# A change to a kernel

A Trainium2 kernel in raw Bass. Each change is traced through the code before it is run; then its result is given, and at the end why.

## The kernel

This version passes the check below. Parts that the changes do not touch are left out, as marked.

~~~python
import concourse.bass as bass
from concourse import mybir
from contextlib import ExitStack
from math import comb as binomial
FP32 = mybir.dt.float32
F32R = mybir.dt.float32r
I32 = mybir.dt.int32
ALU = mybir.AluOpType
ACT = mybir.ActivationFunctionType
AX = mybir.AxisListType
P = 128
STEPS = 8
DT = 1.0 / STEPS
EPS = 1e-5
BABY = 3
LAG = 4
LOW_DVE = (0, 3, 4, 8, 15)
RING = 5
def build(nc, x, adj, alpha, w, d, fc_w, fc_b, router_w, w1, b1, w2, b2, comb_rows, out):
    B, N, D = x.shape
    E = router_w.shape[0]
    NT = N // P
    GB = 2
    GROUPS = B // GB
    T = NT * GB
    ITEMS = GB * E
    W = GB * D
    C = 2 * E
    V = 5 * E
    K = STEPS + 1
    assert D == P and K == BABY * BABY and N == 512
    ctx = ExitStack()
    with ctx:
        def sb(name, shape, dt=FP32):
            return ctx.enter_context(nc.sbuf_tensor(name, shape, dt))
        def sem(name):
            return ctx.enter_context(nc.semaphore(name))
        ident = sb("ident", [P, P])
        ident_dt = sb("ident_dt", [P, P])
        alpha_rows = sb("alpha_rows", [NT, P])
        rows = sb("rows", [E + 2 + E, P])
        cols = sb("cols", [P, NT + E + 2 + E])
        A_COL, B1_COL, D_COL, FB_COL, RT_COL = 0, NT, NT + E, NT + E + 1, NT + E + 2
        node = sb("node", [P, 6, NT])
        ones = sb("ones", [P, P], F32R)
        dclip = sb("dclip", [P, 1])
        w_raw = sb("w_raw", [P, 2, P])
        wT = sb("wT", [P, 2, P])
        LT = sb("LT", [P, BABY, 2, NT, N], F32R)
        M = sb("M", [P, 2, BABY, BABY, D], F32R)
        bias = sb("bias", [P, NT, BABY, D])
        w1s = sb("w1s", [P, 2, E, D], F32R)
        w2s = sb("w2s", [P, 2, E, D], F32R)
        b2s = sb("b2s", [GB * V, GB, D], F32R)
        rts = sb("rts", [P, C], F32R)
        rank_i = sb("rank_i", [P, T, E], I32)
        rank = sb("rank", [P, T, E])
        nhalf = sb("nhalf", [P, T])
        xn = sb("xn", [P, NT, GB, D])
        xg = sb("xg", [P, NT, GB, D])
        x0 = sb("x0", [P, NT, GB, D])
        x0s = sb("x0s", [P, 2, NT, GB, D], F32R)
        GT = sb("GT", [P, GB, BABY, 2, N], F32R)
        y1s = GT[:, 1].rearrange("p i s n -> p (i s n)")[:, 0:2 * T * D] \
            .rearrange("p (s t b c) -> p s t b c", s=2, t=NT, b=GB)
        Q = sb("Q", [P, BABY, NT, GB, D])
        y1 = Q[:, 2]
        x1 = Q[:, 0]
        w12_raw = Q[:, 0:2].rearrange("p k t b c -> p k (t b) c")
        Rp = Q[:, 2].rearrange("p t b c -> p (t b) c")
        scr = sb("scr", [P, 2, K, D])
        SK = scr[:, 0]
        crep = scr[:, 1]
        z = scr[:, 0, 0:T, :].rearrange("p (t b) c -> p t b c", b=GB)
        res = scr[:, 1, 0:T, :].rearrange("p (t b) c -> p t b c", b=GB)
        bn = sb("bn", [P, 2, T, 6])
        mv = sb("mv", [P, 2, 3, T])
        ve = sb("ve", [P, 2, T])
        rstd = sb("rstd", [P, 2, T])
        zT = sb("zT", [P, 2, GB, N], F32R)
        zT_next = sb("zT_next", [P, 2, N], F32R)
        rt = sb("rt", [P, 6, T, E])
        rm = sb("rm", [P, 10, T])
        cc = sb("cc", [P, T, 5, E])
        combT = sb("combT", [GB * V, N], F32R)
        comb_out = sb("comb_out", [GB * V, N])
        work = sb("work", [P, 5, N])
        hid = work[:, 0:2]
        scaled = work[:, 2:5]
        Lnat = work[:, 0:4]
        scs = sb("scs", [P, RING, 2, N], F32R)
        Lns = scs[:, 0:NT, :, :].rearrange("p r s n -> p s r n")
        y2s = scs[:, 0:NT].rearrange("p r s n -> p (r s n)")[:, 0:2 * T * D] \
            .rearrange("p (s t b c) -> p s t b c", s=2, t=NT, b=GB)
        yT = sb("yT", [P, N])
        outs = sb("outs", [P, GB, NT, D])
        b2_raw = yT[0:GB * V, :].rearrange("p (s b c) -> p s b c", s=2, c=D)
        b2_high = outs[0:GB * V, 0, 0:GB, :]
        v2_diag = outs[:, 1]
        def rep(i):
            if i % E < 6:
                return GT[:, i // E].rearrange("p i s n -> p (i s) n")[:, i % E, :].bitcast(FP32)
            return Q[:, 1 + i // E].rearrange("p t b c -> p (t b c)").rearrange("p (r n) -> p r n", n=N)[:, i % E - 6, :]
        bank = [ctx.enter_context(nc.psum_tensor(f"bank{i}", [P, 512], FP32)) for i in range(8)]
        rows_in, alpha_in, w_in, fc_in, w12_in, b2_in = (
            sem(n) for n in ("rows_in", "alpha_in", "w_in", "fc_in", "w12_in", "b2_in"))
        adj_in = [sem(f"adj_in{t}") for t in range(NT)]
        adj_scaled = sem("adj_scaled")
        pool_const, pool_own = sem("pool_const"), sem("pool_own")
        rows_t, w_t, cols_ready, sig_exp = sem("rows_t"), sem("w_t"), sem("cols_ready"), sem("sig_exp")
        node_ready = sem("node_ready")
        set_own = sem("set_own")
        lnat_ready, lnat_hi, lnat_lo = sem("lnat_ready"), sem("lnat_hi"), sem("lnat_lo")
        wt_ready, weff_mm = sem("wt_ready"), sem("weff_mm")
        pow_mm, pow_ready = sem("pow_mm"), sem("pow_ready")
        lt_mm, lt_hi, lt_lo = sem("lt_mm"), sem("lt_hi"), sem("lt_lo")
        fr_mm, crep_mm, crep_ready = sem("fr_mm"), sem("crep_mm"), sem("crep_ready")
        m_sum, m_hi, m_lo = sem("m_sum"), sem("m_hi"), sem("m_lo")
        ones_ready, v2_mm, v2_read = sem("ones_ready"), sem("v2_mm"), sem("v2_read")
        wsp_hi, wsp_lo = sem("wsp_hi"), sem("wsp_lo")
        small_ready, b2_zero = sem("small_ready"), sem("b2_zero")
        x_in = [sem(f"x_in{b}") for b in range(GB)]
        xg_copied = sem("xg_copied")
        ln_own = [sem("ln1_own"), sem("ln2_own")]
        ln_ve = [sem("ln1_ve"), sem("ln2_ve")]
        ln_rstd = [sem("ln1_rstd"), sem("ln2_rstd")]
        x0_ready = sem("x0_ready")
        x0_hi, x0_lo = sem("x0_hi"), sem("x0_lo")
        x0t_mm, x0t_hi, x0t_lo = sem("x0t_mm"), sem("x0t_hi"), sem("x0t_lo")
        gt_mm, gt_hi, gt_lo = sem("gt_mm"), sem("gt_hi"), sem("gt_lo")
        q_mm, q_ready = sem("q_mm"), sem("q_ready")
        y2_hi, y2_lo = sem("y2_hi"), sem("y2_lo")
        y1_mm, y1_add = sem("y1_mm"), sem("y1_add")
        y1_hi, y1_lo = sem("y1_hi"), sem("y1_lo")
        xq_ready = sem("xq_ready")
        h8_mm, x1_add = sem("h8_mm"), sem("x1_add")
        z_ready, res_ready = sem("z_ready"), sem("res_ready")
        zt_mm, zt_hi, zt_lo = sem("zt_mm"), sem("zt_hi"), sem("zt_lo")
        zt_moved = sem("zt_moved")
        lg_mm, rt_own, rt_pre, rt_exp, comb_ready = (sem(n) for n in ("lg_mm", "rt_own", "rt_pre", "rt_exp", "comb_ready"))
        ct_mm, ct_copied, ct_high = sem("ct_mm"), sem("ct_copied"), sem("ct_high")
        comb_stored = sem("comb_stored")
        rep_in = [sem(f"rep_in{k}") for k in range(5)]
        up_mm, gelu_done, sc_ready = sem("up_mm"), sem("gelu_done"), sem("sc_ready")
        sc_hi, down_mm = sem("sc_hi"), sem("down_mm")
        sc_lo_pool, sc_lo_dve = sem("sc_lo_pool"), sem("sc_lo_dve")
        yt_copied, ot_mm = sem("yt_copied"), sem("ot_mm")
        out_add = sem("out_add")
        out_stored = sem("out_stored")
        LN_OWN = T + 2
        RT_OWN = 23
        GT_BANK = [2, 3, 0, 1]
        Y1_BANK = [2, 3, 0, 1]
        H8_BANK = [4, 5, 6, 7]
        REP_ITEMS = [0, 2, 6, 8, 14]
        Z_ITEM = 11
        UP_BANK, SUM_BANK = [4, 5, 6], [0, 1]
        X0_BANK, X0_SETUP = [0, 5], [6, 7]
        CREP_BANK, FR_BANK, V2_BANK = [1, 2, 3], [2, 0, 7], 2
        ZT_BANK, OT_BANK, LG_BANK, CT_BANK = [7, 3], [2, 6], 7, 7
        x_v = x.rearrange("(g b) (t p) c -> g b p t c", b=GB, p=P)
        out_v = out.rearrange("(g b) (t p) c -> g b p t c", b=GB, p=P)
        def of_group(v, g, b):
            return v[bass.ds(g, 1), b, :, :, :].rearrange("o p t c -> p (o t) c")
        def q_tile(i):
            return (i // 2) % GB, 2 * (i // 4) + i % 2
        def zt_part(s, b):
            return zT_next[:, s, :] if b == GB - 1 else zT[:, s, b, :]
        def wait_low(engine, h, i):
            by_dve = sum(k <= i for k in LOW_DVE)
            if i in LOW_DVE:
                engine.wait_ge(sc_lo_dve, len(LOW_DVE) * h + by_dve)
            else:
                engine.wait_ge(sc_lo_pool, (ITEMS - len(LOW_DVE)) * h + i + 1 - by_dve)
        block = ctx.enter_context(nc.Block())
        @block.sync
        def _(sp):
# ... lines 178 to 180 left out
            def load_x(g):
                for b in range(GB):
                    sp.dma_start(xn[:, :, b, :], of_group(x_v, g, b)).then_inc(x_in[b], 16)
            def next_x(g):
                sp.wait_ge(x0_ready, g)
                sp.wait_ge(xg_copied, g)
                load_x(g)
            def store(h):
                for b in range(GB):
                    sp.wait_ge(out_add, 1 + GB * h + b + 1)
                    sp.dma_start(of_group(out_v, h, b), outs[:, b, :, :]).then_inc(out_stored, 16)
            load_x(0)
            for t in range(NT):
                sp.dma_start(Lnat[:, t, :], adj[t * P:(t + 1) * P, :]).then_inc(adj_in[t], 16)
            sp.dma_start(w_raw[:, 0, :], w).then_inc(w_in, 16)
            for k, src in ((D_COL, d), (FB_COL, fc_b)):
                sp.dma_start(rows[k - NT:k - NT + 1, :], src.rearrange("(o p) -> o p", o=1)).then_inc(rows_in, 16)
            for k, src in ((B1_COL, b1), (RT_COL, router_w)):
                sp.dma_start(rows[k - NT:k - NT + E, :], src).then_inc(rows_in, 16)
            sp.dma_start(w_raw[:, 1, :], fc_w).then_inc(fc_in, 16)
            sp.dma_start(w12_raw[:, 0], w1.rearrange("e c f -> c e f")).then_inc(w12_in, 16)
            sp.dma_start(w12_raw[:, 1], w2.rearrange("e f c -> f e c")).then_inc(w12_in, 16)
# ... lines 203 to 207 left out
            def replicate(h, k, count, b, e):
                first = rep(b * E + e)
                dst = bass.AP(first.tensor, first.offset, [list(first.ap[0]), [N, count], [1, N]])
                src = comb_rows[bass.ds(h, 1), b, e:e + count, :].rearrange("o e n -> (o e) n").partition_broadcast(P)
                sp.dma_start(dst, src).then_inc(rep_in[k], 16)
            def expert_weights(h, g=None):
                sp.wait_ge(ct_copied, h + 1)
                for b in range(GB):
                    sp.dma_start(comb_rows[bass.ds(h, 1), b, :, :].rearrange("o e n -> (o e) n"),
                                 comb_out[b * V + 4 * E:(b + 1) * V, :]).then_inc(comb_stored, 16)
                if g is not None:
                    sp.wait_ge(q_ready, T * g + T)
                else:
                    sp.wait_ge(sc_ready, ITEMS * h)
                sp.wait_ge(comb_stored, 32 * h + 32)
                replicate(h, 0, 2, 0, 0)
                replicate(h, 1, 4, 0, 2)
                if g is not None:
                    sp.wait_ge(y1_add, NT * g + NT)
                replicate(h, 2, 2, 0, 6)
                if g is not None:
                    sp.wait_ge(h8_mm, NT * g + NT)
                replicate(h, 3, 6, 1, 0)
# ... lines 231 to 244 left out
        def _(pool):
            nc.gpsimd.memset(ident[:, :], 0.0).then_inc(pool_own, 1)
            pool.wait_ge(pool_own, 1)
            nc.gpsimd.affine_select(out=ident[:, :], in_=ident[:, :], compare_op=ALU.not_equal, fill=1.0,
                                    base=0, pattern=[[-1, P]], channel_multiplier=1).then_inc(pool_const, 1)
            nc.gpsimd.iota(rank_i[:, :, :], pattern=[[0, T], [-1, E]], base=E, channel_multiplier=0)
# ... lines 251 to 254 left out
            def inverse_root(n, g):
                pool.wait_ge(ln_ve[n], g + 1)
                nc.gpsimd.tensor_tensor(rstd[:, n, :], ve[:, n, :], nhalf[:, :], ALU.pow).then_inc(ln_rstd[n], 1)
            def low_x0(g):
                for b in range(GB):
                    pool.wait_ge(x0_hi, GB * g + b + 1)
                    nc.gpsimd.tensor_tensor(x0s[:, 1, :, b], x0[:, :, b], x0s[:, 0, :, b].bitcast(FP32),
                                            ALU.subtract).then_inc(x0_lo, 1)
            def item_low(h, i):
                pool.wait_ge(sc_hi, ITEMS * h + i + 1)
                nc.gpsimd.tensor_tensor(scs[:, i % RING, 1, :], scaled[:, i % 3, :],
                                        scs[:, i % RING, 0, :].bitcast(FP32), ALU.subtract).then_inc(sc_lo_pool, 1)
            def residual(h):
                pool.wait_ge(z_ready, h + 1)
                pool.wait_ge(out_add, 1 + GB * h)
                nc.gpsimd.tensor_tensor(res, x1, z, ALU.add).then_inc(res_ready, 1)
# ... lines 271 to 277 left out
            def iteration(g, first=False, final=False):
# ... lines 279 to 287 left out
                if first:
                    inverse_root(1, g)
                else:
                    for i in range(ITEMS):
                        if i not in LOW_DVE:
                            item_low(g - 1, i)
                        if i == 2:
# ... lines 295 to 299 left out
            residual(GROUPS - 1)
            for i in range(ITEMS):
                if i not in LOW_DVE:
                    item_low(GROUPS - 1, i)
        @block.scalar
        def _(act):
            def high(dst, src):
                return nc.scalar.activation(dst, src, ACT.Copy)
            act.wait_ge(cols_ready, 1)
            nc.scalar.activation(node[:, 0, :], cols[:, A_COL:A_COL + NT], ACT.Exp, scale=-1.0).then_inc(sig_exp, 1)
            def high_x0(g):
                act.wait_ge(x0_ready, g + 1)
                for b in range(GB):
                    high(x0s[:, 0, :, b], x0[:, :, b]).then_inc(x0_hi, 1)
            def copy_x(g):
                act.wait_ge(x0_ready, g + 1)
                if not (isinstance(g, int) and g == 0):
                    act.wait_ge(xq_ready, g)
                high(xg[:, :, :, :], xn[:, :, :, :]).then_inc(xg_copied, 1)
            def high_x0t(g, banks=X0_BANK):
                for b in range(GB):
                    act.wait_ge(x0t_mm, GB * g + b + 1)
                    high(GT[:, b, 0, 0, :], bank[banks[b]][:, :]).then_inc(x0t_hi, 1)
            def high_gt(g, k, turn):
                act.wait_ge(gt_mm, 2 * GB * g + turn + 1)
                high(GT[:, k // 2, 1 + k % 2, 0, :], bank[GT_BANK[k]][:, :]).then_inc(gt_hi, 1)
            def high_lt(k, tiles=range(NT)):
                for a in tiles:
                    act.wait_ge(lt_mm, NT * k + a + 1)
                    high(LT[:, k, 0, a, :], bank[4 + a][:, :]).then_inc(lt_hi, 1)
# ... lines 330 to 349 left out
            act.wait_ge(m_sum, BABY)
            high(M[:, 0], SK.rearrange("p (j i) c -> p j i c", i=BABY)).then_inc(m_hi, 1)
            high_lt(2)
            def copy_sum(h, b):
                act.wait_ge(down_mm, ITEMS * h + E * (b + 1))
                if b:
                    act.wait_ge(ot_mm, GB * h + b)
                high(yT[:, :], bank[SUM_BANK[b]][:, :]).then_inc(yt_copied, 1)
            def high_z(g, b):
                act.wait_ge(zt_mm, GB * g + b + 1)
                high(zt_part(0, b), bank[ZT_BANK[b]][:, :]).then_inc(zt_hi, 1)
            def route_exp(h):
                act.wait_ge(rt_pre, h + 1)
                nc.scalar.activation(rt[:, 1], rt[:, 0], ACT.Exp).then_inc(rt_exp, 1)
            def move_zt(h):
                act.wait_ge(zt_lo, GB * h + GB)
                high(zT[:, :, GB - 1, :], zT_next[:, :, :]).then_inc(zt_moved, 1)
            def copy_comb(h):
                act.wait_ge(ct_mm, h + 1)
                if not (isinstance(h, int) and h == 0):
                    act.wait_ge(comb_stored, 32 * h)
                high(comb_out[:, :], bank[CT_BANK][0:GB * V, :]).then_inc(ct_copied, 1)
                high(combT[:, :], bank[CT_BANK][0:GB * V, :]).then_inc(ct_high, 1)
            def item_high(h, i):
                act.wait_ge(sc_ready, ITEMS * h + i + 1)
                if i >= RING:
                    act.wait_ge(down_mm, ITEMS * h + i - RING + 1)
                high(scs[:, i % RING, 0, :], scaled[:, i % 3, :]).then_inc(sc_hi, 1)
            def experts(h, g=None, more=False):
                for i in range(ITEMS):
                    act.wait_ge(up_mm, ITEMS * h + i + 1)
                    if i >= 2:
                        act.wait_ge(sc_ready, ITEMS * h + i - 1)
                    e = i % E
                    nc.scalar.activation(hid[:, i % 2, :], bank[UP_BANK[i % 3]][:, :], ACT.Gelu,
                                         bias=cols[:, B1_COL + e:B1_COL + e + 1]).then_inc(gelu_done, 1)
                    if i >= 1:
                        item_high(h, i - 1)
                    if i == Z_ITEM + 1 and g is not None:
                        high_z(g, 0)
                    if i == Z_ITEM + 2:
                        if g is not None:
                            high_z(g, 1)
                        copy_sum(h, 0)
                item_high(h, ITEMS - 1)
                if g is not None:
                    route_exp(g)
                if more:
                    high_x0t(g + 1)
                copy_sum(h, 1)
            def iteration(g, first=False, final=False):
# ... lines 401 to 415 left out
                if first:
# ... lines 417 to 422 left out
                    route_exp(g)
                else:
                    experts(g - 1, g, not final)
                    if not final:
# ... lines 427 to 436 left out
        def _(dve):
            v = nc.vector
            def low(dst, src, hi):
                return v.tensor_tensor(dst, src, hi.bitcast(FP32), ALU.subtract)
            def ln_stats(n, g, src, t):
                v.bn_stats(bn[:, n, t, :], src[:, t // GB, t % GB, :]).then_inc(ln_own[n], 1)
            def ln_var(n, g):
# ... lines 444 to 448 left out
                dve.wait_ge(ln_own[n], LN_OWN * g + T + 1)
                v.tensor_tensor(mv[:, n, 1, :], mv[:, n, 1, :], mv[:, n, 1, :], ALU.mult)
                v.tensor_scalar(mv[:, n, 0, :], mv[:, n, 0, :], 0.5, None, ALU.mult)
                v.tensor_scalar(mv[:, n, 2, :], mv[:, n, 2, :], 1.0 / D, EPS, ALU.mult, ALU.add).then_inc(ln_own[n], 1)
                dve.wait_ge(ln_own[n], LN_OWN * g + T + 2)
                v.scalar_tensor_tensor(out=ve[:, n, :], in0=mv[:, n, 1, :], scalar=0.25, in1=mv[:, n, 2, :],
                                       op0=ALU.mult, op1=ALU.add).then_inc(ln_ve[n], 1)
            def ln_scale(n, dst, src, t):
                return v.tensor_scalar(dst[:, t // GB, t % GB, :], src[:, t // GB, t % GB, :],
                                       mv[:, n, 0, t:t + 1], rstd[:, n, t:t + 1], ALU.subtract, ALU.mult)
            def norm_x_stats(g, b):
                dve.wait_ge(x_in[b], 16 * g + 16)
                for t in range(NT):
                    ln_stats(0, g, xn, t * GB + b)
            def norm_x_scale(g, part, parts):
                if part == 0:
                    dve.wait_ge(ln_rstd[0], g + 1)
                for t in range(T * part // parts, T * (part + 1) // parts):
                    last = ln_scale(0, x0, xn, t)
                if part == parts - 1:
                    last.then_inc(x0_ready, 1)
            own = [0]
            def step(ins):
                own[0] += 1
                ins.then_inc(set_own, 1)
                dve.wait_ge(set_own, own[0])
            def low_lt(k, tiles=range(NT)):
                for a in tiles:
                    dve.wait_ge(lt_hi, NT * k + a + 1)
                    low(LT[:, k, 1, a, :], bank[4 + a][:, :], LT[:, k, 0, a, :]).then_inc(lt_lo, 1)
            def low_x0t(g, b, banks=X0_BANK):
                dve.wait_ge(x0t_hi, GB * g + b + 1)
                low(GT[:, b, 0, 1, :], bank[banks[b]][:, :], GT[:, b, 0, 0, :]).then_inc(x0t_lo, 1)
            def low_gt(g, k, turn):
                dve.wait_ge(gt_hi, 2 * GB * g + turn + 1)
                low(GT[:, k // 2, 1 + k % 2, 1, :], bank[GT_BANK[k]][:, :],
                    GT[:, k // 2, 1 + k % 2, 0, :]).then_inc(gt_lo, 1)
            def power_out(n, first, count, src):
                dve.wait_ge(pow_mm, n)
                v.tensor_copy(Rp[:, first - 1:first - 1 + count, :],
                              src[:, 0:count * P].rearrange("p (k c) -> p k c", c=P)).then_inc(pow_ready, 1)
            dve.wait_ge(rows_t, 1)
            v.tensor_copy(cols[:, 0:NT], bank[0][:, 0:NT]).then_inc(cols_ready, 1)
            dve.wait_ge(sig_exp, 1)
            step(v.tensor_scalar(node[:, 1, :], node[:, 0, :], 1.0, None, ALU.add))
            step(v.reciprocal(node[:, 2, :], node[:, 1, :]))
            v.tensor_scalar(node[:, 3, :], node[:, 2, :], DT * 0.5, None, ALU.mult).then_inc(node_ready, 1)
            step(v.tensor_scalar(node[:, 0, :], node[:, 2, :], -DT * 0.5, 1.0 - DT, ALU.mult, ALU.add))
            for b in range(GB):
                norm_x_stats(0, b)
            ln_var(0, 0)
            dve.wait_ge(pool_const, 1)
            def diagonal(t):
                dve.wait_ge(adj_scaled, t + 1)
                diag = Lnat[:, t, t * P:(t + 1) * P]
                v.scalar_tensor_tensor(out=diag, in0=ident[:, :], scalar=node[:, 0, t:t + 1],
                                       in1=diag, op0=ALU.mult, op1=ALU.add).then_inc(lnat_ready, 1)
            for t in range(NT):
                diagonal(t)
            norm_x_scale(0, 0, 1)
            low_lt(0, [0])
            for b in range(GB):
                dve.wait_ge(x0_hi, b + 1)
                low(x0s[:, 1, :, b], x0[:, :, b], x0s[:, 0, :, b]).then_inc(x0_lo, 1)
                low_lt(0, [b + 1])
            low_lt(0, range(GB + 1, NT))
            dve.wait_ge(rows_t, 2)
            dve.wait_ge(w_t, 1)
            v.tensor_copy(cols[:, NT:], bank[1][:, 2 * P:2 * P + E + 2 + E]).then_inc(cols_ready, 1)
            dve.wait_ge(cols_ready, 2)
            step(v.tensor_scalar(dclip[:, :], cols[:, D_COL:D_COL + 1], 0.0, 1.0, ALU.max, ALU.min))
            v.tensor_copy(wT[:, 0, :], bank[1][:, 0:P])
            v.tensor_scalar(wT[:, 1, :], bank[1][:, 0:P], dclip[:, :], None, ALU.mult).then_inc(wt_ready, 1)
            v.tensor_scalar(ident_dt[:, :], ident[:, :], DT, None, ALU.mult)
            v.tensor_scalar(ones[:, :], ident[:, :], 0.0, 1.0, ALU.mult, ALU.add).then_inc(ones_ready, 1)
            dve.wait_ge(weff_mm, 1)
            v.tensor_scalar(Rp[:, 0, :], bank[1][:, P:2 * P], DT, None, ALU.mult).then_inc(pow_ready, 1)
            low_gt(0, 0, 0)
            low_gt(0, 2, 1)
            power_out(1, 2, 1, bank[3])
            for b in range(GB):
                low_x0t(0, b, X0_SETUP)
            step(v.tensor_reduce(node[:, 4, :], Lnat, AX.X, ALU.add))
            power_out(2, 3, 2, bank[3])
            low_lt(1, [0])
            power_out(3, 5, 4, bank[1])
            def sum_powers(i):
                for k in range(STEPS - i):
                    last = v.scalar_tensor_tensor(out=SK[:, k, :], in0=Rp[:, i - 1, :], scalar=DT * binomial(k + i, i),
                                                  in1=ident_dt[:, :] if i == 1 else SK[:, k, :],
                                                  op0=ALU.mult, op1=ALU.add)
                step(last)
            dve.wait_ge(pow_ready, 4)
            sum_powers(1)
            low_lt(1, [1])
            sum_powers(2)
            low_lt(1, [2])
            for c in range(BABY):
                dve.wait_ge(crep_mm, c + 1)
                for r in range(BABY):
                    k = STEPS - (BABY * c + r)
                    last = v.tensor_scalar(crep[:, k, :], bank[CREP_BANK[c]][:, r * D:(r + 1) * D],
                                           float(binomial(STEPS, k)), None, ALU.mult)
                last.then_inc(crep_ready, 1)
            sum_powers(3)
            low_lt(1, [3])
            for i in range(4, STEPS):
                sum_powers(i)
            step(v.tensor_copy(rts[:, 0:E], cols[:, RT_COL:RT_COL + E]))
            low(rts[:, E:C], cols[:, RT_COL:RT_COL + E], rts[:, 0:E])
            dve.wait_ge(b2_in, 16 * 4 * GB)
            step(v.tensor_copy(b2_high.bitcast(F32R), b2_raw[:, 1]))
            step(v.tensor_tensor(b2_high, b2_raw[:, 1], b2_high, ALU.subtract))
            step(v.tensor_copy(b2s[:, :, :], b2_raw[:, 0]))
            v.tensor_tensor(b2s[:, :, :], b2s[:, :, :].bitcast(FP32), b2_high, ALU.add).then_inc(small_ready, 1)
            for c in range(BABY):
                dve.wait_ge(fr_mm, c + 1)
                for r in range(BABY):
                    k = STEPS - (BABY * c + r)
                    src = bank[FR_BANK[c]][:, r * D:(r + 1) * D]
                    if k == STEPS:
                        last = v.tensor_copy(SK[:, k, :], src)
                    else:
                        last = v.scalar_tensor_tensor(out=SK[:, k, :], in0=src, scalar=float(binomial(STEPS, k)),
                                                      in1=ident_dt[:, :] if k == STEPS - 1 else SK[:, k, :],
                                                      op0=ALU.mult, op1=ALU.add)
                last.then_inc(m_sum, 1)
                if c > 0:
                    low_gt(0, 2 * c - 1, 1 + c)
            dve.wait_ge(m_hi, 1)
            low(M[:, 1], SK.rearrange("p (j i) c -> p j i c", i=BABY), M[:, 0]).then_inc(m_lo, 1)
            low_lt(2, [0])
            def bias_term(i):
                cj = crep.rearrange("p (j i) c -> p j i c", i=BABY)
                for t in range(NT):
                    last = v.scalar_tensor_tensor(out=bias[:, t], in0=cj[:, :, i, :], scalar=node[:, 3 + i, t:t + 1],
                                                  in1=cj[:, :, 0, :] if i == 1 else bias[:, t],
                                                  op0=ALU.mult, op1=ALU.add)
                step(last)
            dve.wait_ge(crep_ready, BABY)
            bias_term(1)
            dve.wait_ge(v2_mm, 1)
            v.tensor_tensor(v2_diag, bank[V2_BANK][:, :].rearrange("p (t c) -> p t c", c=P),
                            ident[:, :].unsqueeze(1).to_broadcast([P, NT, P]), ALU.mult).then_inc(v2_read, 1)
            dve.wait_ge(v2_read, 1)
            step(v.tensor_reduce(node[:, 5, :], v2_diag, AX.X, ALU.add))
            bias_term(2)
            low_lt(2, range(1, NT))
            def route(h):
                def per_token(k):
                    return rm[:, k, :].unsqueeze(2).to_broadcast([P, T, E])
                def twice(a):
                    return a.unsqueeze(2).to_broadcast([P, T, 2, E])
                def largest(prob, k):
                    return [
                        lambda: v.tensor_reduce(rm[:, k, :], prob, AX.X, ALU.max),
                        lambda: v.tensor_tensor(rt[:, 5], prob, per_token(k), ALU.is_equal),
                        lambda: v.tensor_tensor(rt[:, 5], rt[:, 5], rank[:, :, :], ALU.mult),
                        lambda: v.tensor_reduce(rm[:, 9, :], rt[:, 5], AX.X, ALU.max),
                    ]
                lg = bank[LG_BANK][:, 0:T * C].rearrange("p (t s e) -> p t e s", s=2, e=E)
                before_exp = [
                    lambda: v.tensor_reduce(rt[:, 2], lg, AX.X, ALU.add),
                    lambda: v.tensor_reduce(rm[:, 0, :], rt[:, 2], AX.X, ALU.max),
                ]
                after_exp = [
                    lambda: v.tensor_reduce(rm[:, 1, :], rt[:, 1], AX.X, ALU.add),
                    lambda: v.reciprocal(rm[:, 2, :], rm[:, 1, :]),
                    lambda: v.tensor_tensor(rt[:, 0], rt[:, 1], per_token(2), ALU.mult),
                    *largest(rt[:, 0], 3),
                    lambda: v.tensor_tensor(rt[:, 3], rt[:, 5], per_token(9), ALU.is_equal),
                    lambda: v.scalar_tensor_tensor(out=rt[:, 2], in0=rt[:, 3], scalar=-2.0, in1=rt[:, 0],
                                                   op0=ALU.mult, op1=ALU.add),
                    *largest(rt[:, 2], 4),
                    lambda: v.tensor_tensor(rt[:, 4], rt[:, 5], per_token(9), ALU.is_equal),
                    lambda: v.tensor_tensor(rt[:, 3], rt[:, 3], rt[:, 4], ALU.add),
                    lambda: v.tensor_tensor(rm[:, 5, :], rm[:, 3, :], rm[:, 4, :], ALU.add),
                    lambda: v.tensor_scalar(rm[:, 6, :], rm[:, 5, :], 1e-12, None, ALU.max),
                    lambda: v.reciprocal(rm[:, 7, :], rm[:, 6, :]),
                    lambda: v.tensor_tensor(rt[:, 5], rt[:, 3], rt[:, 0], ALU.mult),
                    lambda: v.tensor_tensor(rt[:, 4], rt[:, 5], per_token(7), ALU.mult),
                    lambda: v.tensor_copy(cc[:, :, 0:4:2, :].bitcast(F32R), twice(rt[:, 4])),
                ]
                assert len(before_exp) + len(after_exp) == RT_OWN, len(before_exp) + len(after_exp)
                def step(n):
                    (before_exp + after_exp)[n]().then_inc(rt_own, 1)
                    dve.wait_ge(rt_own, RT_OWN * h + n + 1)
                def start():
                    dve.wait_ge(lg_mm, h + 1)
                    for n in range(len(before_exp)):
                        step(n)
                    v.tensor_tensor(rt[:, 0], rt[:, 2], per_token(0), ALU.subtract).then_inc(rt_pre, 1)
                def go_on(part, parts=4):
                    if part == 0:
                        dve.wait_ge(rt_exp, h + 1)
                    n, m = len(before_exp), len(after_exp)
                    for k in range(n + m * part // parts, n + m * (part + 1) // parts):
                        step(k)
                    if part == parts - 1:
                        v.tensor_copy(cc[:, :, 4, :], rt[:, 4])
                        v.tensor_tensor(cc[:, :, 1:4:2, :], twice(rt[:, 4]), cc[:, :, 0:4:2, :],
                                        ALU.subtract).then_inc(comb_ready, 1)
                return start, go_on
            def low_z(g, b):
                dve.wait_ge(zt_hi, GB * g + b + 1)
                low(zt_part(1, b), bank[ZT_BANK[b]][:, :], zt_part(0, b)).then_inc(zt_lo, 1)
            def add_out(h, b):
                dve.wait_ge(ot_mm, GB * h + b + 1)
                dve.wait_ge(res_ready, h + 1)
                dve.wait_ge(out_stored, 1 + 32 * h)
                v.tensor_tensor(outs[:, b, :, :], bank[OT_BANK[b]][:, :].rearrange("p (t c) -> p t c", c=D),
                                res[:, :, b, :], ALU.add).then_inc(out_add, 1)
            def scale_item(h, i):
                dve.wait_ge(gelu_done, ITEMS * h + i + 1)
                if i in REP_ITEMS:
                    dve.wait_ge(rep_in[REP_ITEMS.index(i)], 16 * h + 16)
                if i >= 3:
                    wait_low(dve, h, i - 3)
                v.tensor_tensor(scaled[:, i % 3, :], hid[:, i % 2, :], rep(i),
                                ALU.mult).then_inc(sc_ready, 1)
            def item_low(h, i):
                dve.wait_ge(sc_hi, ITEMS * h + i + 1)
                low(scs[:, i % RING, 1, :], scaled[:, i % 3, :], scs[:, i % RING, 0, :]).then_inc(sc_lo_dve, 1)
            def norm_x1(g, part):
                if part in (1, 2):
# ... lines 674 to 679 left out
                elif 6 <= part < 9:
# ... lines 681 to 684 left out
                    if part == 8:
                        last.then_inc(z_ready, 1)
            def experts(h, g=None, more=False):
                for i in range(ITEMS):
                    scale_item(h, i)
                    if i - 1 in LOW_DVE:
                        item_low(h, i - 1)
                    if g is not None:
                        norm_x1(g, i)
                    if i in (Z_ITEM + 1, Z_ITEM + 2) and g is not None:
                        low_z(g, i - Z_ITEM - 1)
                if ITEMS - 1 in LOW_DVE:
                    item_low(h, ITEMS - 1)
                add_out(h, 0)
                if g is not None:
                    route_start, route_on = route(g)
                    route_start()
                if more:
# ... lines 703 to 705 left out
                    low_gt(g + 1, 0, 0)
                elif g is not None:
                    for part in range(4):
                        route_on(part)
# ... lines 710 to 714 left out
            def iteration(g, first=False, final=False):
# ... lines 716 to 721 left out
                def low_y2(p):
                    dve.wait_ge(y2_hi, 2 * g + p + 1)
                    low(y2s[:, 1, 2 * p:2 * p + 2], Q[:, 2, 2 * p:2 * p + 2],
                        y2s[:, 0, 2 * p:2 * p + 2]).then_inc(y2_lo, 1)
                if first:
                    dve.wait_ge(wsp_lo, 2)
                else:
                    dve.wait_ge(res_ready, g)
                for i in range(T):
# ... lines 731 to 743 left out
                def low_y1(t):
                    dve.wait_ge(y1_hi, NT * g + t + 1)
                    low(y1s[:, 1, t], y1[:, t], y1s[:, 0, t]).then_inc(y1_lo, 1)
# ... lines 747 to 764 left out
                if first:
# ... lines 766 to 778 left out
                    route_on(1)
                else:
                    experts(g - 1, g, not final)
            iteration(0, first=True)
# ... lines 783 to 787 left out
        def _(pe):
            def mm3(dst, wh, wl, xh, xl, start, stop):
                pe.matmul(dst, wh, xh, start=start, stop=False)
                pe.matmul(dst, wh, xl, start=False, stop=False)
                return pe.matmul(dst, wl, xh, start=False, stop=stop)
            def nodes_product_tile(k, t):
                b, pw = k // 2, k % 2
                last = mm3(bank[GT_BANK[k]][:, :], x0s[:, 0, t, b, :], x0s[:, 1, t, b, :],
                           LT[:, pw, 0, t, :], LT[:, pw, 1, t, :], t == 0, t == NT - 1)
                if t == NT - 1:
                    last.then_inc(gt_mm, 1)
            def nodes_product(k):
                for t in range(NT):
                    nodes_product_tile(k, t)
            def transpose_x0(b, banks=X0_BANK):
                for t in range(NT):
                    last = pe.transpose(bank[banks[b]][:, t * P:(t + 1) * P], x0[:, t, b, :], ident[:, :])
                last.then_inc(x0t_mm, 1)
            def times_powers(dst, left, c):
                first = BABY * c
                if first == 0:
                    pe.matmul(dst[:, 0:D], left, ident[:, :], start=True, stop=True)
                    first = 1
                return pe.matmul(dst[:, (first - BABY * c) * D:BABY * D], left, Rp[:, first - 1:BABY * (c + 1) - 1, :],
                                 start=True, stop=True)
            def power_tile(k, a):
                for t in range(NT):
                    c = slice(a * P, (a + 1) * P)
                    last = mm3(bank[4 + a][:, :], Lns[:, 0, t, c], Lns[:, 1, t, c],
                               LT[:, k - 1, 0, t, :], LT[:, k - 1, 1, t, :], t == 0, t == NT - 1)
                last.then_inc(lt_mm, 1)
            pe.wait_ge(pool_const, 1)
            pe.wait_ge(alpha_in, 16)
            pe.transpose(bank[0][:, 0:NT], alpha_rows[:, :], ident[0:NT, 0:NT]).then_inc(rows_t, 1)
            for t in range(NT):
                pe.wait_ge(lnat_ready, t + 1)
                for a in range(NT):
                    last = pe.transpose(bank[4 + a][:, t * P:(t + 1) * P], Lnat[:, t, a * P:(a + 1) * P], ident[:, :])
                    if t == NT - 1:
                        last.then_inc(lt_mm, 1)
# ... lines 828 to 832 left out
            R = E + 2 + E
            pe.transpose(bank[1][:, 2 * P:2 * P + R], rows[:, :], ident[0:R, 0:R]).then_inc(rows_t, 1)
            pe.wait_ge(w_in, 16)
            pe.transpose(bank[1][:, 0:P], w_raw[:, 0, :], ident[:, :]).then_inc(w_t, 1)
            pe.wait_ge(x0_lo, GB)
            nodes_product(2)
            pe.wait_ge(wt_ready, 1)
            pe.matmul(bank[1][:, P:2 * P], wT[:, 1, :], wT[:, 0, :], start=True, stop=True).then_inc(weff_mm, 1)
            for b in range(GB):
                transpose_x0(b, X0_SETUP)
# ... lines 843 to 858 left out
            def feature_powers(c):
                times_powers(bank[FR_BANK[c]], w_raw[:, 1, :], c).then_inc(fr_mm, 1)
            pe.wait_ge(fc_in, 16)
            pe.wait_ge(crep_ready, 2)
# ... lines 863 to 882 left out
            def horner(src, banks, done, ready, parts):
                for tiles, count in parts:
                    pe.wait_ge(ready, count)
                    for t in range(NT):
                        yield tiles, t
                        for m in tiles:
                            c = slice(t * P, (t + 1) * P)
                            last = mm3(bank[banks[t]][:, 0:W], LT[:, 2, 0, m, c], LT[:, 2, 1, m, c],
                                       src[:, 0, m], src[:, 1, m], m == 0, m == NT - 1)
                        if tiles[-1] == NT - 1:
                            last.then_inc(done, 1)
            def logits(h):
                pe.wait_ge(zt_lo, GB * h + GB)
                for t in range(T):
                    for s in range(2):
                        c = slice((t // GB) * P, (t // GB + 1) * P)
                        last = pe.matmul(bank[LG_BANK][:, t * C:(t + 1) * C], zt_part(s, t % GB)[:, c], rts[:, :],
                                         start=(s == 0), stop=(s == 1))
                last.then_inc(lg_mm, 1)
            def transpose_comb(h):
                pe.wait_ge(comb_ready, h + 1)
                for t in range(NT):
                    last = pe.transpose(bank[CT_BANK][0:GB * V, t * P:(t + 1) * P],
                                        cc[:, t * GB:(t + 1) * GB, :, :].rearrange("p b k e -> p (b k e)"), ident[:, :])
                last.then_inc(ct_mm, 1)
            def transpose_z(g, b):
                pe.wait_ge(z_ready, g + 1)
                for t in range(NT):
                    last = pe.transpose(bank[ZT_BANK[b]][:, t * P:(t + 1) * P], z[:, t, b, :], ident[:, :])
                last.then_inc(zt_mm, 1)
            def transpose_out(h, b):
                pe.wait_ge(yt_copied, GB * h + b + 1)
                for t in range(NT):
                    last = pe.transpose(bank[OT_BANK[b]][:, t * P:(t + 1) * P], yT[:, t * P:(t + 1) * P], ident[:, :])
                last.then_inc(ot_mm, 1)
            def experts(h, g=None, more=False):
                for s in range(ITEMS + LAG):
                    if s < ITEMS:
                        b, e = s // E, s % E
                        if s >= 3:
                            pe.wait_ge(gelu_done, ITEMS * h + s - 2)
                        elif g is not None:
                            pe.wait_ge(x1_add, NT * g + s + 1)
                        elif UP_BANK[s] in OT_BANK:
                            pe.wait_ge(out_add, 1 + GB * h)
                        if s == E:
                            pe.wait_ge(zt_moved, h + 1)
                        mm3(bank[UP_BANK[s % 3]][:, :], w1s[:, 0, e, :], w1s[:, 1, e, :],
                            zT[:, 0, b, :], zT[:, 1, b, :], True, True).then_inc(up_mm, 1)
                        if e == LAG - 1:
                            pe.matmul(bank[SUM_BANK[b]][:, :], b2s[:, b, :], combT[:, :], start=True, stop=False)
                    if s == Z_ITEM and g is not None:
                        transpose_z(g, 0)
                    if s == Z_ITEM + 1 and g is not None:
                        transpose_z(g, 1)
                    if s == ITEMS - 1 and g is not None:
                        logits(g)
                    if s == ITEMS and more:
                        pe.wait_ge(x0_ready, g + 2)
                        transpose_x0(0)
                    if s == ITEMS + 1 and more:
                        pe.wait_ge(gelu_done, ITEMS * h + ITEMS - 2)
                        transpose_x0(1)
                    i = s - LAG
                    if i >= 0:
                        b, e = i // E, i % E
                        wait_low(pe, h, i)
                        mm3(bank[SUM_BANK[b]][:, :], w2s[:, 0, e, :], w2s[:, 1, e, :],
                            scs[:, i % RING, 0, :], scs[:, i % RING, 1, :], False, e == E - 1).then_inc(down_mm, 1)
                    if s == E + LAG + 3:
                        transpose_out(h, 0)
                if more:
                    pe.wait_ge(x0_lo, GB * (g + 1) + GB)
                    pe.wait_ge(out_add, 1 + GB * h + 1)
                    nodes_product(0)
                transpose_out(h, 1)
                if more:
                    nodes_product(1)
                    pe.wait_ge(x0t_lo, GB * g + 2 * GB)
                    nodes_product(2)
            def iteration(g, first=False, final=False):
                if not first:
                    nodes_product(3)
                else:
                    pe.wait_ge(m_lo, 1)
                    pe.wait_ge(v2_read, 1)
                for i in range(T):
                    b, t = q_tile(i)
                    if i in (0, 2):
                        pe.wait_ge(gt_lo, 2 * GB * g + (2 * GB if first else 2 * b + 2))
                    if i >= 4:
                        pe.wait_ge(q_ready, T * g + i - 3)
                    dst = bank[GT_BANK[i % 4]][:, 0:BABY * D]
                    c = slice(t * P, (t + 1) * P)
                    for k in range(BABY):
                        last = mm3(dst, GT[:, b, k, 0, c], GT[:, b, k, 1, c], M[:, 0, :, k, :], M[:, 1, :, k, :],
                                   k == 0, k == BABY - 1)
                    last.then_inc(q_mm, 1)
                    if i == NT - 1 and not first:
                        transpose_comb(g - 1)
                if first:
                    pe.wait_ge(lt_lo, BABY * NT)
                    pe.wait_ge(small_ready, 1)
                for tiles, t in horner(y2s, Y1_BANK, y1_mm, y2_lo, [((0, 1), 2 * g + 1), ((2, 3), 2 * g + 2)]):
                    if tiles[0] == 0:
                        pe.wait_ge(q_ready, T * g + NT + t + 1)
                if not first:
                    pe.wait_ge(ct_high, g)
                for _ in horner(y1s, H8_BANK, h8_mm, y1_lo,
                                [((0,), NT * g + 1), ((1,), NT * g + 2), ((2, 3), NT * g + 4)]):
                    pass
                if first:
                    pe.wait_ge(x0_ready, g + 2)
                    transpose_x0(0)
                    pe.wait_ge(x1_add, NT * g + 2)
                    transpose_x0(1)
                    pe.wait_ge(x0_lo, GB * (g + 2))
                    nodes_product(0)
                    nodes_product(1)
                    transpose_z(g, 0)
                    pe.wait_ge(x0t_lo, GB * (g + 2))
                    nodes_product(2)
                    pe.wait_ge(gt_lo, 2 * GB * (g + 1) + 2)
                    transpose_z(g, 1)
                    logits(g)
                else:
                    experts(g - 1, g, not final)
            iteration(0, first=True)
            with pe.Fori(1, GROUPS - 1) as g:
                iteration(g)
            iteration(GROUPS - 1, final=True)
            transpose_comb(GROUPS - 1)
            pe.wait_ge(ct_high, GROUPS)
            experts(GROUPS - 1)
_INS = ['x', 'adj', 'L0_gnn_alpha_train', 'L0_gnn_w', 'L0_gnn_d', 'L0_gnn_fc_in_w', 'L0_gnn_fc_in_b',
        'L0_ffn_router_w', 'L0_ffn_w1', 'L0_ffn_b1', 'L0_ffn_w2', 'L0_ffn_b2']
def kernel(**inputs):
# ... lines 1020 to 1025 left out
    for name in _INS:
        a = _np.ascontiguousarray(inputs[name])
        arrays[f"in_{name}_dram"] = a
        args.append(nc.dram_tensor(f"in_{name}_dram", a.shape, _mybir.dt.from_np(a.dtype), kind="ExternalInput").ap())
    shape = arrays["in_x_dram"].shape
    E, (B, N) = inputs["L0_ffn_router_w"].shape[0], shape[0:2]
    args.append(nc.dram_tensor("comb_rows", (B // 2, 2, E, N), _mybir.dt.float32, kind="Internal").ap())
    args.append(nc.dram_tensor("out_0_dram", shape, _mybir.dt.float32, kind="ExternalOutput").ap())
# ... lines 1034 to 1037 left out
~~~

## The check

Each version is built for the chip and then run in the instruction-level simulator with its race detector on. The run must end, and the outputs must be finite and agree with the reference within bounds. A version can fail by a data race, a semaphore race, a deadlock, NaN or inf, wrong values, a read of memory that it has not written, or a refusal by the build. The simulator fills memory that was never written with NaN and refuses most reads of bytes that still belong to an earlier tile.

## Change 1, to the kernel above

~~~diff
--- before.py
+++ after.py
@@ -13,9 +13,9 @@
 DT = 1.0 / STEPS
 EPS = 1e-5
 BABY = 3
-LAG = 4
-LOW_DVE = (0, 3, 4, 8, 15)
-RING = 5
+LAG = 5
+LOW_DVE = (3, 4, 9, 12, 15)
+RING = 6
 def build(nc, x, adj, alpha, w, d, fc_w, fc_b, router_w, w1, b1, w2, b2, comb_rows, out):
     B, N, D = x.shape
     E = router_w.shape[0]
@@ -36,7 +36,6 @@
         def sem(name):
             return ctx.enter_context(nc.semaphore(name))
         ident = sb("ident", [P, P])
-        ident_dt = sb("ident_dt", [P, P])
         alpha_rows = sb("alpha_rows", [NT, P])
         rows = sb("rows", [E + 2 + E, P])
         cols = sb("cols", [P, NT + E + 2 + E])
@@ -44,8 +43,6 @@
         node = sb("node", [P, 6, NT])
         ones = sb("ones", [P, P], F32R)
         dclip = sb("dclip", [P, 1])
-        w_raw = sb("w_raw", [P, 2, P])
-        wT = sb("wT", [P, 2, P])
         LT = sb("LT", [P, BABY, 2, NT, N], F32R)
         M = sb("M", [P, 2, BABY, BABY, D], F32R)
         bias = sb("bias", [P, NT, BABY, D])
@@ -88,6 +85,8 @@
         hid = work[:, 0:2]
         scaled = work[:, 2:5]
         Lnat = work[:, 0:4]
+        w_raw = work[:, 4, 0:2 * P].rearrange("p (k c) -> p k c", c=P)
+        wT = work[:, 4, 2 * P:4 * P].rearrange("p (k c) -> p k c", c=P)
         scs = sb("scs", [P, RING, 2, N], F32R)
         Lns = scs[:, 0:NT, :, :].rearrange("p r s n -> p s r n")
         y2s = scs[:, 0:NT].rearrange("p r s n -> p (r s n)")[:, 0:2 * T * D] \
@@ -96,6 +95,7 @@
         outs = sb("outs", [P, GB, NT, D])
         b2_raw = yT[0:GB * V, :].rearrange("p (s b c) -> p s b c", s=2, c=D)
         b2_high = outs[0:GB * V, 0, 0:GB, :]
+        ident_dt = outs[:, 0, GB, :]
         v2_diag = outs[:, 1]
         def rep(i):
             if i % E < 6:
@@ -519,7 +519,7 @@
             step(v.tensor_scalar(dclip[:, :], cols[:, D_COL:D_COL + 1], 0.0, 1.0, ALU.max, ALU.min))
             v.tensor_copy(wT[:, 0, :], bank[1][:, 0:P])
             v.tensor_scalar(wT[:, 1, :], bank[1][:, 0:P], dclip[:, :], None, ALU.mult).then_inc(wt_ready, 1)
-            v.tensor_scalar(ident_dt[:, :], ident[:, :], DT, None, ALU.mult)
+            v.tensor_scalar(ident_dt, ident[:, :], DT, None, ALU.mult)
             v.tensor_scalar(ones[:, :], ident[:, :], 0.0, 1.0, ALU.mult, ALU.add).then_inc(ones_ready, 1)
             dve.wait_ge(weff_mm, 1)
             v.tensor_scalar(Rp[:, 0, :], bank[1][:, P:2 * P], DT, None, ALU.mult).then_inc(pow_ready, 1)
@@ -535,7 +535,7 @@
             def sum_powers(i):
                 for k in range(STEPS - i):
                     last = v.scalar_tensor_tensor(out=SK[:, k, :], in0=Rp[:, i - 1, :], scalar=DT * binomial(k + i, i),
-                                                  in1=ident_dt[:, :] if i == 1 else SK[:, k, :],
+                                                  in1=ident_dt if i == 1 else SK[:, k, :],
                                                   op0=ALU.mult, op1=ALU.add)
                 step(last)
             dve.wait_ge(pow_ready, 4)
@@ -570,7 +570,7 @@
                         last = v.tensor_copy(SK[:, k, :], src)
                     else:
                         last = v.scalar_tensor_tensor(out=SK[:, k, :], in0=src, scalar=float(binomial(STEPS, k)),
-                                                      in1=ident_dt[:, :] if k == STEPS - 1 else SK[:, k, :],
+                                                      in1=ident_dt if k == STEPS - 1 else SK[:, k, :],
                                                       op0=ALU.mult, op1=ALU.add)
                 last.then_inc(m_sum, 1)
                 if c > 0:
~~~

### Trace

1. Hunks in diff order.
- Constants: `LAG` 4→5, `LOW_DVE` becomes `(3, 4, 9, 12, 15)` (still five entries), `RING` 5→6. These touch `scs`, the semaphores `sc_lo_pool`, `sc_lo_dve`, `sc_hi`, `down_mm`, and the PE step order over the banks.
- `ident_dt`, `w_raw` and `wT` are no longer allocated.
- `w_raw` and `wT` become the halves of `work[:, 4]`.
- `ident_dt` becomes `outs[:, 0, GB, :]`.
- Three uses of `ident_dt[:, :]` become `ident_dt`.

2. Space. With E=8 (ten replicas per `GT`/`Q` view, V=40, 80 rows), NT=4, T=8, the old bytes per partition are:
- `LT` 49152, `M` 9216, `bias` 6144, `w1s`+`w2s` 16384, `b2s` 1024: 81920.
- `xn`, `xg`, `x0`, `x0s` 20480: 102400. `GT` 24576: 126976. `Q` 12288: 139264. `scr` 9216: 148480.
- `zT`, `zT_next` 12288: 160768. `combT`, `comb_out` 4096: 164864. `work` 10240: 175104. `scs` 20480: 195584. `yT`, `outs` 6144: 201728.
- The seven small square or row buffers 4608, the rest 4636: 210972.
The change adds 4096 for a ring slot and removes 512+1024+1024=2560, giving 212508. The Trainium skill's SBUF page gives about 208 KiB usable, 212992 bytes. It fits, with a few hundred bytes left; rounding of the tiny buffers costs some tens.

3. Do `w_raw` and `wT` collide with other views of `work`? `Lnat = work[:, 0:4]` stops before row 4 and `hid` uses rows 0 and 1. Only `scaled[:, 2]` shares row 4. Its first writer is `scale_item(0, 2)`, in the first `experts` call, after all of setup. The DMA fills `w_raw` before `w_in` and `fc_in`; DVE writes `wT` before `wt_ready`; PE's printed readers finish under `weff_mm` and `fr_mm`, and DVE waits both. The 256+256 columns are disjoint. Closed.

4. Does `ident_dt` collide within `outs`? `b2_high` is `outs[0:80, 0, 0:2, :]`, `v2_diag` is `outs[:, 1]`, and `ident_dt` is `outs[:, 0, 2, :]`: three disjoint pieces. It is written by DVE and read by `sum_powers(1)` and the `m_sum` loop on DVE, with `step` waits in between. `add_out` overwrites it only in the first `experts`. The operand shape remains [128, 128]. Closed.

5. Low-part counts. For i=0, `by_dve`=0 and `wait_low` asks pool for 11h+1; pool does item 0. For i=8, `by_dve`=2, giving 11h+7: pool items 0,1,2,5,6,7,8, exactly seven. For i=9, DVE must reach 5h+3; for i=15, 5h+5. All agree.
DVE issues `item_low(12)` after `scale_item(13)`; it needs `item_high(12)`, which ACT issues after gelu 13 and whose ring wait is `down_mm` 16h+7. PE issues that down product (item 6) at s=11. No cycle there.

6. Ring reuse. `item_high(6)` waits for `down_mm` 16h+1, the reader of slot 0 from item 0. `item_high(15)` waits for 16h+10, through item 9, slot 3. PE issues down item i-6 at s=i-1, before the up product ACT needs next. `Lns` uses slots 0–3, and `y2s`, 2048 elements, fits in slots 0 and 1; a later group's up products follow the earlier down products in PE order. Closed.

7. The bias-seed matmul. `if e == LAG - 1` now fires at s=4 and s=12. The first down products come at s=5 (item 0) and s=13 (item 8), so `start=True` still precedes each accumulation. Bank 0 is complete with item 7, at s=12. Closed.

8. Another use of `LAG` is `if s == E + LAG + 3: transpose_out(h, 0)`. It moves from s=15 to s=16. At s=16 the body also has `if s == ITEMS and more:` followed by `pe.wait_ge(x0_ready, g + 2)` and `transpose_x0(0)`. Order inside the body: the x0 block first, then the down product of item 11, then `transpose_out`.
`X0_BANK = [0, 5]`, so `transpose_x0(0)` writes bank 0. `SUM_BANK = [0, 1]`, so bank 0 holds group h's first sum. ACT reads it in `copy_sum(h, 0)`: `high(yT[:, :], bank[SUM_BANK[b]][:, :]).then_inc(yt_copied, 1)`.
Question: what now makes PE wait for that read before overwriting bank 0?

9. With LAG=4, PE passed `pe.wait_ge(yt_copied, GB * h + b + 1)` at s=15, one step before the x0 transpose. That wait was the guard. With LAG=5 it sits below the transpose in the same step.
Among the remaining PE waits up to that point:
- At s=15, `gelu_done` 16h+13 covers gelu 0–12. ACT issues `copy_sum(h, 0)` at i=`Z_ITEM + 2`=13, after gelu 13, `item_high(12)` and `high_z(g, 1)`. Gelu 12 says nothing about it.
- At s=15, `wait_low(10)` asks pool for 11h+8; it follows `item_high(10)`, which ACT issues at i=11. That is earlier than the copy too.
- `x0_ready` comes from DVE's `norm_x_scale`. Its call for group g+1 is in left-out lines. The printed body depends on `ln_rstd[0]`, not on `yt_copied`.
- `up_mm`, `z_ready` and `zt_lo` (the last in `logits(g)` at s=15) need closer inspection, in the next step.

10. `logits(g)` at s=15 waits `zt_lo` GB*g+2, hence DVE `low_z(g, 1)`, hence `zt_hi` from `high_z(g, 1)`. On ACT at i=13 the code runs `high_z(g, 1)` and only then `copy_sum(h, 0)`. So this wait proves ACT has reached the instruction just before the copy, and no further. The copy waits on `down_mm` 16h+8, which is already met, so the ACT read of bank 0 and the PE write of bank 0 start close together in time.
PE has only the logits matmuls, down item 10, and an `x0_ready` wait in between, with nothing naming the copy. The Trainium skill's PSUM page says the hardware neither arbitrates nor stalls when a TensorE write meets a ScalarE read of one bank and quadrant; it raises a collision. A write landing early would also replace the sum that goes into `yT`.

11. Does the path execute? `more` is `not final`, so it runs in `pe.Fori(1, GROUPS - 1)` bodies, for B of at least 6; B is not printed. The final and trailing calls have `more=False` and skip it. If the hidden `x0_ready` increment came after `add_out(h, 0)`, PE would instead wait for something that needs `transpose_out(h, 0)`, and the result would be a hang. DVE's `experts` prints no such call in its item loop, and `norm_x1` carries the second normalization, so an increment before `experts` is likelier.

12. Other banks: `transpose_x0(1)` into bank 5 waits `gelu_done` 16h+14, covering gelu 13, the last reader of that bank. `transpose_out(h, 0)` writes bank 2, and `nodes_product(0)` waits `out_add` before reusing it. `copy_sum(h, 1)` waits `ot_mm` before rewriting `yT`. These close.

13. Forecast. The aliases, counts and space close. The fault is the lost order at s=16: PE's x0 transpose into bank 0 precedes the `yt_copied` wait, leaving it unordered with ACT's read of the same bank. The missing order holds on every schedule of a looped group, so a data race on bank 0 is expected first; a hang through the hidden `x0_ready` line ranks second.

Verdict before the run: it fails with a data race (chance of passing: 6 in 100).

### Result

The version failed with a data race.

~~~text
PsumBankConflict: PSUM bank conflict (core 0): PE WRITE(bank0) and the earlier Activation READ(bank0) both use PSUM bank 0, partitions 0-31, and nothing orders them: the earlier instruction is Activation instruction #90 and engine PE is only synchronized with Activation instructions through #89.
Prior Instruction I-659 : ACT Activation wait:S[down_mm]>=R[Activation_tmp_592] out=[dt.float32@yT_set:[[512, 128], [1, 512]]] in=[dt.float32@bank0_set:[[512, 128], [1, 512]], 0, 1, 0] func=ActivationFunctionType.Copy  update:S[yt_copied]++1
Current Instruction I-2938 :  PE Matmult wait:S[x0_ready]>=R[PE_tmp_2935] out=[dt.float32@bank0_set:[[512, 128], [1, 128]]] in=[dt.float32@ident_set:[[128, 128], [1, 128]], dt.float32@x0_set:[[1024, 128], [1, 128]]] start_tensor_calc=True stop_tensor_calc=True is_transpose=True tile_size=(128, 128) tile_position=(0, 0) 
~~~

## Trying a fix

Steps 8 to 10 found it: PE's transpose into bank0 (I-2938) is ordered only through Activation #89, while copy #90 (I-659) reads bank0 and raises `yt_copied`. The repair must put that wait before s=16. Returning `transpose_out(h, 0)` to s=15 does so with an existing wait.

~~~diff
--- before.py
+++ after.py
@@ -950,5 +950,5 @@
                         mm3(bank[SUM_BANK[b]][:, :], w2s[:, 0, e, :], w2s[:, 1, e, :],
                             scs[:, i % RING, 0, :], scs[:, i % RING, 1, :], False, e == E - 1).then_inc(down_mm, 1)
-                    if s == E + LAG + 3:
+                    if s == E + LAG + 2:
                         transpose_out(h, 0)
                 if more:
~~~

At s=15 PE now waits for `yt_copied` after down item 10, so the s=16 transpose follows the read of bank 0. The copy needs up item 13 and down item 7, both issued by s=13, and its preceding `item_high(12)` needs only down item 6, so no cycle appears. Bank 2 is used in the same step as before the change. No count or space changes. The remaining risk is a second fault in left-out lines. Chance of passing: 91 in 100.

The patched version passed the check.

The pass bears out the lost order and the placement of the wait. On a chip the patched version was not run. It cures the fault and keeps `LAG = 5`, the new `LOW_DVE` and the ring; `transpose_out(h, 0)` is back at s=15, where it stood before the change. The forecast's "needs only down item 6" is false: `item_high` also waits for `sc_ready`. Its "must put that wait before s=16" is too strict: a wait for `yt_copied` at s=16, ahead of `transpose_x0(0)`, would give the same order. The index `E + LAG + 2` still moves with `LAG`, so tie it to `ITEMS`.

## Why change 1 failed

The rule comes from the message: two engines that use one PSUM bank in the same quadrant of 32 partitions need an order. The Trainium skill's PSUM page agrees: a TensorE write meeting a ScalarE read raises an error, nothing stalls, and the data can be wrong. Before the change, `E + LAG + 3` was 15, one step ahead of the x0 transpose. A chip is exposed whenever timing allows it (not run).

The trace in hindsight. The forecast was right, by the right cause. Steps 8 to 10 decided it: the moved `yt_copied` wait, the shared bank 0, and the reach of `zt_lo` to the instruction just before the copy.

Step 2 is false in "ten replicas per `GT`/`Q` view": `rep` places 6 in `GT` and 2 in `Q`, eight for each b. Its byte total does not use that number and recounts to 212508 against about 212,800. Step 9 is false where it lists `up_mm` among PE's waits: in the printed lines PE only increments it, and ACT waits on it. Of the three names left there for the next step, step 10 takes up `zt_lo` alone.

Steps 9 and 11 leaned on the left-out `x0_ready` call. The message settles that the race is reported first, at the instruction waiting on `x0_ready`. Step 11's hang was only conditional, and the patched version does not have it. The loop does run, which settles the doubt over B.

To carry over. When a pipeline lag constant changes, recompute every step index derived from it, and check whether each wait that guards a reused PSUM bank or buffer still comes before the overwrite, by step and by the order inside one step's body.
